# A change to a kernel

A Trainium2 kernel in raw Bass. Each change is traced through the code before it is run; then its result is given, and at the end why.

## The inputs

From the reference program:

~~~python
kernel_name = 'mk_prb_d1_jaxref_r8_8cc22e'
~~~

The reference program's inputs, by name, type and shape:

~~~text
L0_attn_x: float32 [32, 256, 128]
L0_attn_Wq: float32 [128, 128]
L0_attn_Wk: float32 [128, 128]
L0_attn_Wv: float32 [128, 256]
L0_attn_Wg: float32 [128, 256]
L0_attn_Wgk: float32 [128, 4]
L0_attn_bgk: float32 [4]
L0_attn_Wo: float32 [256, 128]
L0_attn_gnorm_w: float32 [64]
L0_ffn_gate_w: float32 [128, 8]
L0_ffn_w1: float32 [8, 128, 512]
L0_ffn_b1: float32 [8, 512]
L0_ffn_w2: float32 [8, 512, 128]
L0_ffn_b2: float32 [8, 128]
~~~

## The kernel

This version passes the check below. Parts that the changes do not touch are left out, as marked.

~~~python
from contextlib import ExitStack
import concourse.bass as bass
from concourse import mybir
ALU = mybir.AluOpType
ACT = mybir.ActivationFunctionType
AX = mybir.AxisListType
F32 = mybir.dt.float32
BF16 = mybir.dt.bfloat16
I32 = mybir.dt.int32
F32R = mybir.dt.float32r
P = 128
LN_EPS = 1e-5
RMS_EPS = 1e-5
GATE_NORM = 16.0
def turn(i, j, d, n):
    return i + (j + d) // n, (j + d) % n
def inside(i, j, d, n):
    return not isinstance(i, int) or 0 <= i * 2 + j + d < n
class Chain:
    def __init__(self, eng, sem, per_step):
        self.eng, self.sem, self.per_step = eng, sem, per_step
    def begin(self, step):
        self.base, self.n = step * self.per_step, 0
    def up(self, ins):
        ins.then_inc(self.sem, 1)
        self.n += 1
    def wait(self):
        self.eng.wait_ge(self.sem, self.base + self.n)
    def end(self):
        assert self.n == self.per_step
def build_layer(nc, x, Wq, Wk, Wv, Wg, Wgk, bgk, Wo, gnorm_w, gate_w, w1, b1, w2, b2, out):
    SEQS, SEQ, D = x.shape
    TOKENS = SEQS * SEQ
    TILES = TOKENS // P
    H = Wgk.shape[1]
# ... lines 36 to 38 left out
    EXP, _, FF = w1.shape
    FC = FF // P
    NL = EXP + H
    assert D == P and H * DK == P and SEQ == 2 * P and HV == 2 * P and FF == 4 * P
    GT = 4
# ... lines 44 to 47 left out
    LS = P // GT
    R = 8
    BLOCKS = TILES + EXP - 1
    TURNS = -(-BLOCKS // R)
# ... lines 52 to 57 stand in the diff
    TE = TILES * EXP
    TH = TILES * H
    KC = TE // P
# ... lines 61 to 68 stand in the diff
        def sb(name, shape, dt=F32):
            return ctx.enter_context(nc.sbuf_tensor(name, shape, dt))
        def ps(name, shape):
            return ctx.enter_context(nc.psum_tensor(name, shape, F32))
        def sem(name):
            return ctx.enter_context(nc.semaphore(name))
# ... lines 75 to 80 left out
        before = sb("before", [P, P], BF16)
# ... lines 82 to 86 left out
        ids = sb("ids", [P, TILES], I32)
# ... lines 88 to 99 left out
        wr_pad = sb("wr_pad", [P, LS])
        wo_raw = sb("wo_raw", [P, 2, D])
        wo_sb = sb("wo_sb", [P, 2, D])
        gn_col = sb("gn_col", [P, 1])
# ... lines 104 to 119 stand in the diff
        ex = sb("ex", [P, TILES, EXP])
        sumex = sb("sumex", [P, TILES])
# ... lines 122 to 137 left out
        nb_i = sb("nb_i", [EXP, P], I32)
        nb = sb("nb", [EXP, P], BF16)
        first_of = sb("first_of", [EXP, HT, EXP], BF16)
        up_to_e = sb("up_to_e", [EXP, EXP], BF16)
        ends = sb("ends", [P, EXP])
# ... lines 143 to 148 stand in the diff
        be = sb("be", [P, BLOCKS], I32)
        x_hi = [sb(f"x_hi{j}", [P, SEQ], F32R) for j in range(2)]
        x_lo = [sb(f"x_lo{j}", [P, SEQ], F32R) for j in range(2)]
        gcB = [sb(f"gcB{j}", [P, 2 * H, P]) for j in range(2)]
        E = [sb(f"E{j}", [P, 2, H * P]) for j in range(2)]
        qb = sb("qb", [P, 2, SEQ])
# ... lines 155 to 163 left out
        pr = sb("pr", [P, 2, H * P])
        sq = sb("sq", [P, 2, HV])
        ms = [sb(f"ms{j}", [P, 2 * H]) for j in range(2)]
        msn = [sb(f"msn{j}", [P, 2 * H]) for j in range(2)]
        rms = [sb(f"rms{j}", [P, 2 * H]) for j in range(2)]
# ... lines 169 to 182 stand in the diff
        psKS = ps("psKS", [P, 512])
        psA = ps("psA", [P, 2, 512])
        psO = ps("psO", [P, 512])
        psT = ps("psT", [P, 512])
        ps_terms = [psKS[:, 0:2 * HC], psT[:, P:P + 2 * HC]]
# ... lines 188 to 192 left out
        w_loaded = sem("w_loaded")
        gc_stored = [sem(f"gc_stored{a}") for a in range(2)]
# ... lines 195 to 201 stand in the diff
        dve_stats = sem("dve_stats")
        rstd_ready = sem("rstd_ready")
        xt_ps_ready = sem("xt_ps_ready")
        xT_copied = sem("xT_copied")
# ... lines 206 to 226 left out
        rows_made = sem("rows_made")
        blank_made = sem("blank_made")
# ... lines 229 to 231 left out
        band_made = sem("band_made")
        dve_late = sem("dve_late")
# ... lines 234 to 239 stand in the diff
        qk_ready = sem("qk_ready")
        vg_ready = sem("vg_ready")
# ... lines 242 to 262 left out
        res_ready = sem("res_ready")
# ... lines 264 to 266 left out
        sidx_ready = sem("sidx_ready")
        xgn_ready = sem("xgn_ready")
        xgT_ps_ready = sem("xgT_ps_ready")
        xgT_copied = sem("xgT_copied")
        w_copied = sem("w_copied")
# ... lines 272 to 282 stand in the diff
        ps_pair = [psA, psVG]
        block = ctx.enter_context(nc.Block(no_gpsimd_drain=True))
        @block.sync
        def _(sp):
            def load_x(g):
                sp.dma_start(x_all[:, g * GT:(g + 1) * GT, 0:D], x_t[:, g * GT:(g + 1) * GT, :]).then_inc(x_loaded[g], 16)
            for g in range(GROUPS - GT):
                load_x(g)
            sp.dma_start(bgk_bc[:], bgk.partition_broadcast(P)).then_inc(small_loaded, 16)
            for a in range(2):
                sp.dma_start(gn_col[a * DV:(a + 1) * DV, :], gnorm_w.rearrange("(d a) -> d a", a=1)).then_inc(small_loaded, 16)
            sp.dma_start(b1_rows[:], b1.rearrange("e (c f) -> (e c) f", f=P)).then_inc(small_loaded, 16)
            sp.dma_start(wo_raw[:], Wo.rearrange("(a p) d -> p a d", p=P)).then_inc(small_loaded, 16)
            for g in range(GROUPS - GT, GROUPS):
# ... lines 297 to 303 stand in the diff
                sp.wait_ge(act_decay, a * DECAY_N + 4)
                sp.dma_start(gc_rows[:, a, :], gcT[:, a, :]).then_inc(gc_stored[a], 16)
                sp.wait_ge(act_decay, a * DECAY_N + 5)
                sp.dma_start(eq_rows[:, a, :], eqT[:, a, :]).then_inc(eq_stored[a], 16)
            store_decays(0)
            sp.wait_ge(gc_stored[0], 16)
            def load_gc(i, j):
                s = i * 2 + j
                sp.dma_start(gcB[j][:].rearrange("p h t -> p (h t)"),
                             gc_dram[bass.ds(s * 2 * H, 2 * H), :].rearrange("r t -> (r t)").partition_broadcast(P)).then_inc(gcB_loaded[j], 16)
# ... lines 314 to 323 stand in the diff
            load_gc(0, 1)
            load_eq(0, 1)
            def step(i, j):
                s = i * 2 + j
# ... lines 328 to 335 stand in the diff
            sp.wait_ge(blank_made, 2)
            step(0, 0)
            clear(0)
            clear(1)
            step(0, 1)
            store_decays(1)
            clear(2)
            clear(3)
            step(1, 0)
            sp.dma_start(w1b[:, :, FF + FC:WB], b2.partition_broadcast(P)).then_inc(w_loaded, 16)
            step(1, 1)
            sp.wait_ge(gc_stored[1], 16)
            sp.wait_ge(eq_stored[1], 16)
            for j in range(2):
                for k in range(4):
                    clear(4 + j * 4 + k)
                step(2, j)
            with sp.Fori(3, 3 + EXP // 2) as i:
                for j in range(2):
# ... lines 355 to 393 stand in the diff
            def const(ins):
# ... lines 395 to 401 left out
            nc.gpsimd.memset(centre[:], 1.0 - 1.0 / D).then_inc(first_consts, 1)
            pool.wait_ge(first_consts, 4)
            nc.gpsimd.affine_select(out=centre[:], in_=centre[:], pattern=[[1, P]], compare_op=ALU.is_equal,
                                    fill=-1.0 / D, base=0, channel_multiplier=-1).then_inc(first_consts, 1)
            nc.gpsimd.memset(wr_pad[:], 0.0).then_inc(first_consts, 1)
# ... lines 407 to 413 stand in the diff
            const(nc.gpsimd.memset(neg_half_ident[:], -0.5))
# ... lines 415 to 437 left out
            const(nc.gpsimd.iota(ids[:], pattern=[[P, TILES]], base=0, channel_multiplier=1))
            const(nc.gpsimd.iota(rev_i[:], pattern=[[-1, EXP]], base=EXP, channel_multiplier=0))
# ... lines 440 to 446 stand in the diff
                pool.wait_ge(first_band, 1)
# ... lines 448 to 455 left out
            def rms_step(i, j):
                s = i * 2 + j
                pool.wait_ge(dve_ms, (s + 1) * MS_N)
                nc.gpsimd.tensor_tensor(rms[j][:], msn[j][:], neg_half[:, 0:2 * H], ALU.pow).then_inc(rms_ready, 1)
            def row_terms():
                pool.wait_ge(dve_stats, 2 * STATS_N)
# ... lines 462 to 478 stand in the diff
                if s >= 1:
                    if 2 <= s < SEQS:
                        pool.wait_ge(dve_on, s - 1)
                    if s == 1:
                        scale_logits()
                    rms_step(*divmod(s - 1, 2))
                if s == 2:
                    finish_band()
                if s == PLACE_FROM:
                    pool.wait_ge(dve_late, LATE)
# ... lines 489 to 515 stand in the diff
                for j in range(R):
                    scatter(i, j)
            for j in range(TAIL):
                scatter(TURNS - 1, j)
            for j in range(R):
                pool.wait_ge(scattered[j], (TURNS if j < TAIL else TURNS - 1) * 16)
        @block.tensor
        def _(pe):
            def transpose_x(g):
                pe.wait_ge(x_loaded[g], 16)
                if g >= 2:
                    pe.wait_ge(xT_copied, g - 1)
# ... lines 528 to 539 left out
            ps_lgT = [psO, psKS, psO, psO]
            ps_lg = [psT, psT, psT, psT]
            def logits(S):
                pe.wait_ge(xT_copied, (S + 1) * GT)
                if S == 0:
                    pe.wait_ge(wr_padded, 1)
                if S >= 2:
# ... lines 547 to 553 stand in the diff
                pe.wait_ge(lgT_copied, S + 1)
                if S >= 1:
                    pe.wait_ge(lg_copied, S)
                if S == 2:
# ... lines 558 to 563 left out
            def decay_sums(a):
# ... lines 565 to 570 left out
                nc.tensor.matmul(psT[:, 0:P], lnv[:].rearrange("p t h -> p (t h)"), neg_half_ident[:], start=False, stop=True).then_inc(pe_decay, 1)
# ... lines 572 to 715 left out
            def step(i, j, extra=None, ahead_of_outputs=None):
                first_keys(i, j)
                proj_qk(*turn(i, j, 1, 2))
                scores(i, j)
                project_out(*turn(i, j, -2, 2))
                if extra:
                    extra()
                proj_vg(*turn(i, j, 1, 2))
                state(i, j)
                if ahead_of_outputs:
# ... lines 726 to 732 stand in the diff
            transpose_x(0)
# ... lines 734 to 800 left out
            psY = [psA[:, 0, :], psA[:, 1, :]]
            def transpose_rows(i, j):
                b = i * R + j
                pe.wait_ge(xgn_ready, b + 1)
                if not (isinstance(i, int) and b < 2):
                    pe.wait_ge(xgT_copied, b - 1)
                nc.tensor.transpose(psXT[j % 2][:, 0:P], xgn[j % 4][:], ident[:]).then_inc(xgT_ps_ready, 1)
# ... lines 808 to 817 left out
            def layer2(i, j, e):
                b = i * R + j
                pe.wait_ge(gelu_done, b + 1)
# ... lines 821 to 827 stand in the diff
                                            start=(c == 0), stop=(c == FC - 1))
                last.then_inc(y_ready, 1)
            def expert_of(b):
                return pe.value_load(be[0:1, bass.ds(b, 1)], min_val=0, max_val=EXP - 1)
            def block_step(i, j):
                layer1(i, j)
                e = expert_of(i * R + j - 1)
# ... lines 835 to 841 stand in the diff
            pe.wait_ge(qe_ready, SEQS)
# ... lines 843 to 856 left out
            pe.wait_ge(res_ready, SEQS - 1)
# ... lines 858 to 869 left out
        def _(act):
# ... lines 871 to 873 left out
            act.dma_start(wk_sb[:], Wk).then_inc(proj_loaded, 16)
# ... lines 875 to 884 stand in the diff
                nc.scalar.copy(wr_pad[:, 0:NL], psVG[:, 1, 0:NL]).then_inc(wr_padded, 1)
            def w_high():
                act.wait_ge(w_centred, 1)
                nc.scalar.copy(w_hi[:, 0:2 * P], psQK[:, 0:2 * P]).then_inc(w_hi_ready, 1)
                nc.scalar.copy(w_hi[:, 2 * P:2 * P + HV], psVG[:, 0, 0:HV]).then_inc(w_hi_ready, 1)
                nc.scalar.activation(w_hi[:, 2 * P + HV:], psVG[:, 0, HV:2 * HV], ACT.Copy, scale=0.5).then_inc(w_hi_ready, 1)
            ps_lgT = [psO, psKS, psO, psO]
            def copy_lgT(S):
                act.wait_ge(lgT_ps_ready, S + 1)
                if S >= 2:
                    act.wait_ge(lg_ps_ready, S - 1)
                nc.scalar.copy(lgT[S % 2], ps_lgT[S][:]).then_inc(lgT_copied, 1)
            def copy_lg(S):
                act.wait_ge(lg_ps_ready, S + 1)
                n = GT * GT
                nc.scalar.copy(lg[:, S * n:(S + 1) * n, :].rearrange("p (g k) n -> p g k n", k=GT),
                               psT[:].rearrange("p (k g n) -> p g k n", g=GT, n=LS)[:, :, :, 0:NL]).then_inc(lg_copied, 1)
# ... lines 902 to 920 left out
            def copy_b1():
                act.wait_ge(pe_decay, 1)
                nc.scalar.copy(w1b[:, :, FF:FF + FC], psT[:, 3 * P:3 * P + EXP * FC].rearrange("p (e c) -> p e c", c=FC)).then_inc(b1_copied, 1)
# ... lines 924 to 927 left out
            def copy_qk(i, j):
# ... lines 929 to 933 left out
                if isinstance(i, int) and s in BY_HALVES:
                    for b in range(2):
                        nc.scalar.activation(qb[:, b, :], psQK[:, 0:SEQ], ACT.Identity, scale=qmask[:, b:b + 1])
                    nc.scalar.copy(kT, psQK[:, SEQ:2 * SEQ]).then_inc(qk_copied, 1)
                else:
                    nc.scalar.copy(qk_sb[:], psQK[:]).then_inc(qk_copied, 1)
            def tanh(i, j):
                s = i * 2 + j
                act.wait_ge(vg_ready, s + 1)
                if not (isinstance(i, int) and s == 0):
# ... lines 944 to 950 stand in the diff
                act.wait_ge(vg_ready, s + 1)
                if not (isinstance(i, int) and s < 2):
                    act.wait_ge(o_ready, s - 1)
                nc.scalar.copy(v_sb[j][:], psVG[:, :, 0:HV]).then_inc(v_copied, 1)
# ... lines 955 to 964 left out
            def square(i, j):
                s = i * 2 + j
                act.wait_ge(o_ready, s + 1)
                if not (isinstance(i, int) and s == 0):
                    act.wait_ge(dve_ms, (s - 1) * MS_N + 1)
                nc.scalar.activation(sq[:].rearrange("p k n -> p (k n)"), psO[:], ACT.Square).then_inc(sq_ready, 1)
            def copy_oT(i, j):
# ... lines 972 to 975 left out
                nc.scalar.copy(oT[:].rearrange("p a t -> p (a t)"), psT[:]).then_inc(oT_copied, 1)
            def copy_last_oT():
                act.wait_ge(oT_ps_ready, SEQS)
                act.wait_ge(wo_ready, SEQS - 1)
# ... lines 980 to 986 stand in the diff
                if inside(i, j, -1, SEQS):
                    square(*turn(i, j, -1, 2))
                if inside(i, j, -2, SEQS):
                    copy_oT(*turn(i, j, -2, 2))
                if inside(i, j, 1, SEQS):
                    exp_dec(*turn(i, j, 1, 2))
                    copy_qk(*turn(i, j, 1, 2))
                if aside:
                    aside()
                if inside(i, j, 1, SEQS):
                    tanh(*turn(i, j, 1, 2))
                    copy_v(*turn(i, j, 1, 2))
            copy_xT(0)
            pad_wr()
            act.wait_ge(xT_copied, 1)
# ... lines 1002 to 1083 left out
            def block_step(i, j):
                if not (isinstance(i, int) and i * R + j + 1 >= BLOCKS):
                    copy_rows(*turn(i, j, 1, R))
                gelu(i, j)
# ... lines 1088 to 1106 left out
        def _(dve):
# ... lines 1108 to 1113 left out
            def variances(a):
                half = slice(a * HT, (a + 1) * HT)
                c_stats.wait()
                c_stats.up(nc.vector.tensor_tensor(mdif[:, half], stats[:, half, 1], stats[:, half, 4], ALU.subtract))
                c_stats.up(nc.vector.scalar_tensor_tensor(vpe[:, half], stats[:, half, 2], D * LN_EPS, stats[:, half, 5], ALU.add, ALU.add))
                c_stats.wait()
                c_stats.up(nc.vector.scalar_tensor_tensor(msq[:, half], mdif[:, half], 0.25, mdif[:, half], ALU.mult, ALU.mult))
                c_stats.wait()
                c_stats.up(nc.vector.scalar_tensor_tensor(vpe[:, half], vpe[:, half], 1.0 / D, msq[:, half], ALU.mult, ALU.add))
                c_stats.up(nc.vector.tensor_tensor(msum[:, half], stats[:, half, 1], stats[:, half, 4], ALU.add))
                assert c_stats.n == (a + 1) * STATS_N
# ... lines 1125 to 1131 stand in the diff
                c.up(ins)
                if name:
                    assert ROUTE[name] == c.n, (name, c.n)
                c.wait()
# ... lines 1136 to 1139 left out
            def w_low():
                dve.wait_ge(w_hi_ready, 1)
                nc.vector.tensor_tensor(w_lo[:, 0:2 * P], psQK[:, 0:2 * P], w_hi[:, 0:2 * P].bitcast(F32), ALU.subtract).then_inc(w_split, 1)
                dve.wait_ge(w_hi_ready, 3)
                nc.vector.tensor_tensor(w_lo[:, 2 * P:2 * P + HV], psVG[:, 0, 0:HV], w_hi[:, 2 * P:2 * P + HV].bitcast(F32), ALU.subtract).then_inc(w_split, 1)
                nc.vector.scalar_tensor_tensor(w_lo[:, 2 * P + HV:], psVG[:, 0, HV:2 * HV], 0.5, w_hi[:, 2 * P + HV:].bitcast(F32), ALU.mult, ALU.subtract).then_inc(w_split, 1)
# ... lines 1146 to 1190 left out
            def read_slots():
                for n in range(2):
                    dve.wait_ge(slot_ready, n + 1)
                    half = slice(n * HT, (n + 1) * HT)
                    nc.vector.tensor_tensor(slot_f[:, half, :], psA[:, n, SEQ:2 * SEQ].rearrange("p (t e) -> p t e", e=EXP),
                                            onehot[:, half, :], ALU.mult).then_inc(slot_read, 1)
# ... lines 1197 to 1203 stand in the diff
                c_late.wait()
            def sum_exps():
# ... lines 1206 to 1216 stand in the diff
                    nc.vector.tensor_scalar(wo_sb[:, a, :], wo_raw[:, a, :], gn_col[:, 0:1], float(DV) ** 0.5, ALU.mult, ALU.mult).then_inc(wo_scaled, 1)
            def past_ends():
                late(nc.vector.tensor_tensor(isge[:], bc(iota_f[:, 0:BLOCKS].unsqueeze(2), [P, BLOCKS, EXP - 1]),
# ... lines 1220 to 1225 left out
            def mean_square(i, j):
# ... lines 1227 to 1230 left out
                c_ms.wait()
# ... lines 1232 to 1274 left out
            def normed(i, j):
# ... lines 1276 to 1280 left out
                nc.vector.tensor_tensor(on[:].rearrange("p k (h d) -> p (k h) d", d=DV), og[:].rearrange("p k (h d) -> p (k h) d", d=DV),
                                        bc(rms[j][:].unsqueeze(2), [P, 2 * H, DV]), ALU.mult).then_inc(dve_on, 1)
            def copy_state(i, j):
# ... lines 1284 to 1287 left out
                nc.vector.tensor_tensor(S_sb[:].rearrange("p (c n) -> p c n", c=2), bc(psKS[:, HV:HV + 2 * DV].unsqueeze(1), [P, 2, 2 * DV]),
                                        headmask[:].rearrange("p (c n) -> p c n", c=2), ALU.mult).then_inc(s_copied, 1)
            def make_gate(i, j):
# ... lines 1291 to 1293 left out
                nc.vector.scalar_tensor_tensor(gate[j][:], th[:], 1.0, psVG[:, :, HV:2 * HV], ALU.add, ALU.mult).then_inc(gate_ready, 1)
# ... lines 1295 to 1303 stand in the diff
                if inside(i, j, 0, SEQS):
                    make_gate(i, j)
                if inside(i, j, 2, SEQS):
                    split_lo(*turn(i, j, 2, 2))
                if inside(i, j, -1, SEQS):
                    mean_square(*turn(i, j, -1, 2))
                if aside:
                    aside()
                if inside(i, j, 0, SEQS):
                    probs(i, j)
                    decay_k(i, j)
                if behind_keys:
                    behind_keys()
                if inside(i, j, -1, SEQS):
                    gated(*turn(i, j, -1, 2))
                if inside(i, j, 1, SEQS):
                    scale_q(*turn(i, j, 1, 2))
                if inside(i, j, -1, SEQS):
                    normed(*turn(i, j, -1, 2))
                if inside(i, j, 0, SEQS):
                    copy_state(i, j)
                if read:
                    read()
                if inside(i, j, -2, SEQS):
                    residual(*turn(i, j, -2, 2))
                if behind:
                    behind()
# ... lines 1331 to 1384 left out
            step(1, 0, read=read_counts)
            step(1, 1, aside=sum_exps, read=read_totals, behind=expert_blocks)
            dve.wait_ge(act_decay, 2 * DECAY_N)
            step(2, 0, aside=weights, behind_keys=read_ends, behind=slots_to_positions)
# ... lines 1389 to 1395 stand in the diff
                for j in range(2):
# ... lines 1397 to 1403 stand in the diff
            def copy_w(i, j, e):
                b = i * R + j
                if isinstance(i, int) and b < 4:
# ... lines 1407 to 1430 stand in the diff
                if not (isinstance(i, int) and i * R + j + 3 >= BLOCKS):
# ... lines 1432 to 1438 stand in the diff
            make_gate(last, 1)
# ... lines 1440 to 1457 left out
            residual(last, 0)
# ... lines 1459 to 1469 stand in the diff
                    e = block_step(i, j, e)
# ... lines 1471 to 1486 stand in the diff
def kernel(**inputs):
# ... lines 1488 to 1493 left out
    for name in _INS:
        a = _np.ascontiguousarray(inputs[name])
        arrays[f"in_{name}_dram"] = a
        args.append(nc.dram_tensor(f"in_{name}_dram", a.shape, _mybir.dt.from_np(a.dtype), kind="ExternalInput").ap())
    shape = inputs["L0_attn_x"].shape
    args.append(nc.dram_tensor("out_0_dram", shape, _mybir.dt.float32, kind="ExternalOutput").ap())
# ... lines 1500 to 1502 left out
~~~

## The check

Each version is built for the chip and then run in the instruction-level simulator with its race detector on. The run must end, and the outputs must be finite and agree with the reference within bounds. A version can fail by a data race, a semaphore race, a deadlock, NaN or inf, wrong values, a read of memory that it has not written, or a refusal by the build. The simulator fills memory that was never written with NaN and refuses most reads of bytes that still belong to an earlier tile.

## Change 1, to the kernel above

~~~diff
--- before.py
+++ after.py
@@ -52,6 +52,8 @@
     TAIL = BLOCKS - (TURNS - 1) * R
     ROWS = TURNS * R
     XW = D + 4
+    XR = XW + D
+    XH = XR // 2
     CLEARS = 12
     BR = ROWS // CLEARS
     WB = FF + FC + D
@@ -61,8 +63,8 @@
     BAND = (2 * KC - 1) * P
     x_t = x.rearrange("s (k p) d -> p (s k) d", p=P)
     out_rows = out.rearrange("s n d -> (s n) d")
-    out_t = out.rearrange("s (k p) d -> p (s k) d", p=P)
-    sorted_dram = nc.dram_tensor("sorted_rows", [ROWS * P, XW], F32).ap()
+    sorted_dram = nc.dram_tensor("sorted_rows", [ROWS * P, XR], F32).ap()
+    half_rows = sorted_dram.rearrange("r (a c) -> (r a) c", a=2)
     gc_dram = nc.dram_tensor("decay_rows", [TH, P], F32).ap()
     eq_dram = nc.dram_tensor("decay_exp_rows", [TH, P], F32).ap()
     with ExitStack() as ctx:
@@ -104,16 +106,16 @@
         bgk_bc = sb("bgk_bc", [P, H])
         b1_rows = sb("b1_rows", [EXP * FC, P])
         w1b = sb("w1b", [P, EXP, WB])
-        xT_all = sb("xT_all", [P, SEQS, SEQ])
-        w2_sb = xT_all[:, 0:EXP * FC * D // SEQ, :].rearrange("p s n -> p (s n)").rearrange("p (e c d) -> p e c d", c=FC, d=D)
-        x_all = sb("x_all", [P, TILES, XW])
+        x_all = sb("x_all", [P, TILES, XR])
+        xT_all = x_all[:, :, XW:XR]
+        w2_sb = xT_all[:, 0:EXP * FC, :].rearrange("p (e c) d -> p e c d", c=FC)
         stats = sb("stats", [P, TILES, 6])
         msum = sb("msum", [P, TILES])
         neg_mean = sb("neg_mean", [P, TILES])
         mdif = sb("mdif", [P, TILES])
         msq = sb("msq", [P, TILES])
         vpe = sb("vpe", [P, TILES])
-        rstd = x_all[:, :, D + 2]
+        rstd = x_all[:, :, D]
         lg = sb("lg", [P, TILES, NL])
         lmax = sb("lmax", [P, TILES])
         d_all = sb("d_all", [P, TILES, EXP])
@@ -143,6 +145,8 @@
         slot_f = sb("slot_f", [P, TILES, EXP])
         pos = sb("pos", [P, TILES])
         pos_i = sb("pos_i", [P, TILES], I32)
+        half_f = sb("half_f", [P, 2, TILES - WHOLE])
+        half_i = sb("half_i", [P, 2, TILES - WHOLE], I32)
         blank = sb("blank", [P, BR, XW])
         isge = sb("isge", [P, BLOCKS, EXP - 1])
         be_f = sb("be_f", [P, BLOCKS])
@@ -169,14 +173,13 @@
         og = sb("og", [P, 2, HV])
         on = sb("on", [P, 2, HV])
         oT = sb("oT", [P, 4, P])
-        res = [sb(f"res{j}", [P, 2, D]) for j in range(2)]
         sidx = [sb(f"sidx{j}", [P, 1], I32) for j in range(R)]
-        xg = [sb(f"xg{j}", [P, XW]) for j in range(R)]
+        xg = [sb(f"xg{j}", [P, XR]) for j in range(R)]
         xgn = [sb(f"xgn{j}", [P, D]) for j in range(4)]
         xgT = [sb(f"xgT{j}", [P, P]) for j in range(2)]
         wbuf = [t[:].rearrange("p k n -> p (k n)")[:, 0:WB] for t in (gcB[0], gcB[1], E[0], E[1])]
         hid = [t[:].rearrange("p k (c n) -> p (k c) n", n=P) for t in (v_sb[0], th)]
-        yb = [sb(f"yb{j}", [P, D]) for j in range(2)]
+        yb = [pr[:].rearrange("p r n -> p (r n)")[:, j * D:(j + 1) * D] for j in range(R)]
         yw = [sb(f"yw{j}", [P, D]) for j in range(R)]
         psQK = ps("psQK", [P, 512])
         psVG = ps("psVG", [P, 2, 512])
@@ -195,7 +198,6 @@
         eq_stored = [sem(f"eq_stored{a}") for a in range(2)]
         eqB_loaded = [sem(f"eqB_loaded{j}") for j in range(2)]
         gcB_loaded = [sem(f"gcB_loaded{j}") for j in range(2)]
-        res_stored = [sem(f"res_stored{j}") for j in range(2)]
         xg_loaded = [sem(f"xg_loaded{j}") for j in range(R)]
         scattered = [sem(f"scattered{j}") for j in range(R)]
         pool_consts = sem("pool_consts")
@@ -234,6 +236,8 @@
         wo_scaled = sem("wo_scaled")
         sort_cleared = sem("sort_cleared")
         placed = sem("placed")
+        placed_low = sem("placed_low")
+        res_placed = sem("res_placed")
         w_split = sem("w_split")
         hi_ready = sem("hi_ready")
         lo_ready = sem("lo_ready")
@@ -272,11 +276,12 @@
         h_ready = sem("h_ready")
         gelu_done = sem("gelu_done")
         y_ready = sem("y_ready")
-        dve_y = sem("dve_y")
+        y_taken = sem("y_taken")
+        y_out = sem("y_out")
         STATS_N = HT + 5
         DECAY_N = 6
         W_LOADS = 1 + EXP * (1 + FC)
-        MS_N, Y_N = 2, 2
+        MS_N = 2
         LAST = SEQS - 1
         BY_HALVES = (0, 1, LAST)
         HEADS_IN_TURN = (2, 3, 0, 1)
@@ -297,7 +302,7 @@
                 load_x(g)
             cleared = sorted_dram.rearrange("(p a n) c -> p a n c", p=P, n=BR)
             def clear(k):
-                sp.dma_start(cleared[:, k:k + 1, :, :].rearrange("p a n c -> p (a n) c"), blank[:]).then_inc(sort_cleared, 16)
+                sp.dma_start(cleared[:, k:k + 1, :, 0:XW].rearrange("p a n c -> p (a n) c"), blank[:]).then_inc(sort_cleared, 16)
             gc_rows = gc_dram.rearrange("(a p) t -> p a t", p=P)
             eq_rows = eq_dram.rearrange("(a p) t -> p a t", p=P)
             def store_decays(a):
@@ -314,10 +319,6 @@
             def load_eq(i, j):
                 s = i * 2 + j
                 sp.dma_start(eqB[j][:], eq_dram[bass.ds((s * 2 + 1) * H, H), :].unsqueeze(1).to_broadcast([H, DK, P])).then_inc(eqB_loaded[j], 16)
-            def store_res(i, j):
-                s = i * 2 + j
-                sp.wait_ge(res_ready, s + 1)
-                sp.dma_start(out_t[:, bass.ds(s * 2, 2), :], res[j][:]).then_inc(res_stored[j], 16)
             load_gc(0, 0)
             sp.wait_ge(eq_stored[0], 16)
             load_eq(0, 0)
@@ -328,8 +329,6 @@
                 if inside(i, j, 2, SEQS):
                     sp.wait_ge(qe_ready, s + 1)
                     load_eq(i + 1, j)
-                if inside(i, j, -3, SEQS):
-                    store_res(*turn(i, j, -3, 2))
                 if inside(i, j, 2, SEQS):
                     sp.wait_ge(e_ready, s + 1)
                     load_gc(i + 1, j)
@@ -355,39 +354,34 @@
                     step(i, j)
                     e = bass.ds((i - 3) * 2 + j, 1)
                     sp.dma_start(w1b[:, e, 0:FF], w1[e, :, :].rearrange("e d f -> d e f")).then_inc(w_loaded, 16)
-            with sp.Fori(3 + EXP // 2, SEQS // 4 + 1) as i:
+            with sp.Fori(3 + EXP // 2, W2_FROM) as i:
                 for j in range(2):
                     step(i, j)
-            sp.wait_ge(hi_ready, EXP * FC * D // SEQ)
-            sp.wait_ge(lo_ready, EXP * FC * D // SEQ)
-            with sp.Fori(SEQS // 4 + 1, SEQS // 4 + 1 + EXP // 2) as i:
+            sp.wait_ge(placed_low, EXP * FC * 16)
+            with sp.Fori(W2_FROM, W2_FROM + EXP // 2) as i:
                 for j in range(2):
                     step(i, j)
-                    e = bass.ds((i - SEQS // 4 - 1) * 2 + j, 1)
+                    e = bass.ds((i - W2_FROM) * 2 + j, 1)
                     for c in range(FC):
                         sp.dma_start(w2_sb[:, e, c, :], w2[e, c * P:(c + 1) * P, :].rearrange("e f d -> f e d")).then_inc(w_loaded, 16)
-            with sp.Fori(SEQS // 4 + 1 + EXP // 2, SEQS // 2 - 1) as i:
+            with sp.Fori(W2_FROM + EXP // 2, SEQS // 2 - 1) as i:
                 for j in range(2):
                     step(i, j)
             def load_block(i, j):
                 b = i * R + j
-                if not (isinstance(i, int) and i == 0):
-                    sp.wait_ge(dve_y, (b - R + 1) * Y_N)
+                sp.wait_ge(y_out, b - R + 1)
                 sp.dma_start(xg[j][:], sorted_dram[bass.ds(b * P, P), :]).then_inc(xg_loaded[j], 16)
-            sp.wait_ge(placed, TILES * 16)
+            sp.wait_ge(placed, (TILES - EXP * FC) * 16)
             for j in range(R):
-                load_block(0, j)
-            for s in range(SEQS - 2, SEQS + 1):
-                step(s // 2, s % 2)
-            for s in range(SEQS - 2, SEQS):
-                store_res(s // 2, s % 2)
+                sp.dma_start(xg[j][:, 0:XH], sorted_dram[j * P:(j + 1) * P, 0:XH]).then_inc(xg_loaded[j], 16)
+            sp.wait_ge(res_placed, (TILES - WHOLE) * 16)
+            for j in range(R):
+                sp.dma_start(xg[j][:, XH:XR], sorted_dram[j * P:(j + 1) * P, XH:XR]).then_inc(xg_loaded[j], 16)
             with sp.Fori(1, TURNS - 1) as i:
                 for j in range(R):
                     load_block(i, j)
             for j in range(TAIL):
                 load_block(TURNS - 1, j)
-            for j in range(2):
-                sp.wait_ge(res_stored[j], SEQS // 2 * 16)
         @block.gpsimd
         def _(pool):
             c = [0]
@@ -407,7 +401,7 @@
             nc.gpsimd.memset(one_col[:], 1.0).then_inc(first_consts, 1)
             nc.gpsimd.memset(blank[:], 0.0).then_inc(blank_made, 1)
             pool.wait_ge(blank_made, 1)
-            nc.gpsimd.memset(blank[:, :, D + 1:D + 2], float(TOKENS)).then_inc(blank_made, 1)
+            nc.gpsimd.memset(blank[:, :, D + 3:D + 4], float(TOKENS)).then_inc(blank_made, 1)
             const(nc.gpsimd.iota(band_i[:], pattern=[[1, BAND]], base=-(KC - 1) * P + BAND, channel_multiplier=-1))
             const(nc.gpsimd.memset(upto[:], 1.0 / GATE_NORM))
             const(nc.gpsimd.memset(sixteenth[:], 1.0 / GATE_NORM))
@@ -440,7 +434,7 @@
             pool.wait_ge(pool_consts, c[0])
             const(nc.gpsimd.tensor_copy(iota_f[:], iota_i[:]))
             assert c[0] == POOL_CONSTS
-            nc.gpsimd.tensor_copy(x_all[:, :, D + 1], ids[:]).then_inc(rows_made, 1)
+            nc.gpsimd.tensor_copy(x_all[:, :, D + 3], ids[:]).then_inc(rows_made, 1)
             pool.wait_ge(proj_loaded, 4 * 16)
             nc.gpsimd.tensor_scalar(wq_sb[:], wq_sb[:], float(DK) ** -0.5, None, ALU.mult).then_inc(wq_scaled, 1)
             def finish_band():
@@ -462,17 +456,27 @@
                 pool.wait_ge(rstd_ready, 2)
                 nc.gpsimd.tensor_scalar(neg_mean[:], msum[:], -0.5, None, ALU.mult).then_inc(rows_made, 1)
                 pool.wait_ge(rows_made, 2)
-                nc.gpsimd.tensor_tensor(x_all[:, :, D + 3], neg_mean[:], rstd[:], ALU.mult).then_inc(rows_made, 1)
+                nc.gpsimd.tensor_tensor(x_all[:, :, D + 1], neg_mean[:], rstd[:], ALU.mult).then_inc(rows_made, 1)
             def scale_logits():
                 pool.wait_ge(dve_route, ROUTE["onehot"])
                 nc.gpsimd.tensor_tensor(d_all[:], d_all[:], rstd[:].unsqueeze(2).to_broadcast([P, TILES, EXP]), ALU.mult).then_inc(logits_scaled, 1)
             def place_rows(t):
                 pool.sem_inc(tick, 1)
-                nc.gpsimd.indirect_dma_start(out=sorted_dram, out_offset=bass.IndirectOffsetOnAxis(ap=pos_i[:, t:t + 1], axis=0),
-                                             in_=x_all[:, t, :], in_offset=None).then_inc(placed, 16)
+                if t < WHOLE:
+                    pool.wait_ge(res_ready, t // 2 + 1)
+                    nc.gpsimd.indirect_dma_start(out=sorted_dram, out_offset=bass.IndirectOffsetOnAxis(ap=pos_i[:, t:t + 1], axis=0),
+                                                 in_=x_all[:, t, :], in_offset=None).then_inc(placed_low if t < EXP * FC else placed, 16)
+                else:
+                    pool.wait_ge(dve_late, LATE + 6)
+                    nc.gpsimd.indirect_dma_start(out=half_rows, out_offset=bass.IndirectOffsetOnAxis(ap=half_i[:, 0, t - WHOLE:t - WHOLE + 1], axis=0),
+                                                 in_=x_all[:, t, 0:XH], in_offset=None).then_inc(placed, 16)
+            def place_res(t):
+                pool.wait_ge(res_ready, t // 2 + 1)
+                nc.gpsimd.indirect_dma_start(out=half_rows, out_offset=bass.IndirectOffsetOnAxis(ap=half_i[:, 1, t - WHOLE:t - WHOLE + 1], axis=0),
+                                             in_=x_all[:, t, XH:XR], in_offset=None).then_inc(res_placed, 16)
             def step(s):
-                t = placed_by(s - 1)
-                n = placed_by(s) - t
+                tiles = placed_in(s)
+                n = len(tiles)
                 if s == 0:
                     mask_dec(0, 0)
                     row_terms()
@@ -489,27 +493,29 @@
                     pool.wait_ge(rows_made, 3)
                     pool.wait_ge(sort_cleared, CLEARS * 16)
                 if n:
-                    place_rows(t)
+                    place_rows(tiles[0])
                 if n == 3:
-                    place_rows(t + 1)
+                    place_rows(tiles[1])
                 if s + 1 < SEQS:
                     if s >= 2:
                         pool.wait_ge(dve_on, s)
                     mask_dec(*divmod(s + 1, 2))
                 if n:
-                    place_rows(t + n - 1)
-            assert placed_by(SEQS) == TILES
+                    place_rows(tiles[-1])
+                if s * 2 - 6 >= WHOLE:
+                    place_res(s * 2 - 6)
+                    place_res(s * 2 - 5)
+            assert sorted(t for s in range(SEQS + 1) for t in placed_in(s)) == list(range(TILES))
             for s in range(SEQS + 1):
                 step(s)
+            for t in range(SEQS * 2 - 4, TILES):
+                place_res(t)
             def scatter(i, j):
                 b = i * R + j
-                pool.wait_ge(dve_y, (b + 1) * Y_N)
                 pool.wait_ge(sidx_ready, b + 1)
+                pool.wait_ge(y_out, b + 1)
                 nc.gpsimd.indirect_dma_start(out=out_rows, out_offset=bass.IndirectOffsetOnAxis(ap=sidx[j][:], axis=0),
-                                             in_=yw[j][:], in_offset=None, bounds_check=TOKENS - 1, oob_is_err=False,
-                                             compute_op=ALU.add).then_inc(scattered[j], 16)
-            for j in range(2):
-                pool.wait_ge(res_stored[j], SEQS // 2 * 16)
+                                             in_=yw[j][:], in_offset=None, bounds_check=TOKENS - 1, oob_is_err=False).then_inc(scattered[j], 16)
             for j in range(R):
                 scatter(0, j)
             for i in range(1, TURNS - 1):
@@ -547,7 +553,7 @@
                     pe.wait_ge(lgT_copied, S)
                 for q in range(GT):
                     g = S * GT + q
-                    last = nc.tensor.matmul(ps_lgT[S][q * LS:(q + 1) * LS, :], wr_pad[:], xT_flat[:, g * GT * P:(g + 1) * GT * P],
+                    last = nc.tensor.matmul(ps_lgT[S][q * LS:(q + 1) * LS, :].rearrange("p (k n) -> p k n", n=P), wr_pad[:], xT_all[:, g * GT:(g + 1) * GT, :],
                                             start=True, stop=True)
                 last.then_inc(lgT_ps_ready, 1)
             def logits_back(S):
@@ -726,7 +732,6 @@
                     ahead_of_outputs()
                 outputs(i, j)
                 transpose_on(*turn(i, j, -1, 2))
-            xT_flat = xT_all[:].rearrange("p s n -> p (s n)")
             pe.wait_ge(first_consts, 3)
             for a in range(8):
                 nc.tensor.matmul(psT[:, 0:P], ident[:], ident[:], start=True, stop=True)
@@ -821,7 +826,7 @@
                 if isinstance(i, int) and b < 2:
                     pe.wait_ge(p_ready, SEQS * 2)
                 else:
-                    pe.wait_ge(dve_y, (b - 2) * Y_N + 1)
+                    pe.wait_ge(y_taken, b - 1)
                 for c in range(FC):
                     last = nc.tensor.matmul(psY[j % 2][:, 0:D], hid[j % 2][:, c, :],
                                             w2_sb[:, bass.ds(e, 1), c, :].rearrange("p a d -> p (a d)"),
@@ -835,7 +840,7 @@
                 if not (isinstance(i, int) and i * R + j + 1 >= BLOCKS):
                     transpose_rows(*turn(i, j, 1, R))
                 layer2(*turn(i, j, -1, R), e)
-            pe.wait_ge(dve_late, LATE + 3)
+            pe.wait_ge(dve_late, LATE + 6)
             pe.wait_ge(w_loaded, W_LOADS * 16)
             first_keys(last, 1)
             scores_by_halves(last, 1)
@@ -875,10 +880,9 @@
             act.dma_start(wvg_sb[:, 0:HV], Wv).then_inc(proj_loaded, 16)
             act.dma_start(wvg_sb[:, HV:2 * HV], Wg).then_inc(proj_loaded, 16)
             act.preload_act_table_set("natural_log_exp_and_others")
-            xT_flat = xT_all[:].rearrange("p s n -> p (s n)")
             def copy_xT(g):
                 act.wait_ge(xt_ps_ready, g + 1)
-                nc.scalar.copy(xT_flat[:, g * GT * P:(g + 1) * GT * P], psA[:, g % 2, :]).then_inc(xT_copied, 1)
+                nc.scalar.copy(xT_all[:, g * GT:(g + 1) * GT, :], psA[:, g % 2, :].rearrange("p (k n) -> p k n", n=P)).then_inc(xT_copied, 1)
             def pad_wr():
                 act.wait_ge(wr_centred, 1)
                 act.wait_ge(first_consts, 6)
@@ -944,7 +948,7 @@
                     act.wait_ge(gate_ready, s)
                 for k in range(2):
                     last = nc.scalar.activation(th[:, k, :], psVG[:, k, HV:2 * HV], ACT.Tanh,
-                                                scale=x_all[:, bass.ds(s * 2 + k, 1), D + 2:D + 3].rearrange("p a d -> p (a d)"))
+                                                scale=x_all[:, bass.ds(s * 2 + k, 1), D:D + 1].rearrange("p a d -> p (a d)"))
                 last.then_inc(th_ready, 1)
             def copy_v(i, j):
                 s = i * 2 + j
@@ -980,7 +984,7 @@
                 nc.scalar.copy(oT[:].rearrange("p a t -> p (a t)"), psO[:]).then_inc(oT_copied, 1)
             def split_hi(i, j):
                 s = i * 2 + j
-                nc.scalar.copy(x_hi[j][:], xT_all[:, bass.ds(s, 1), :].rearrange("p a n -> p (a n)")).then_inc(hi_ready, 1)
+                nc.scalar.copy(x_hi[j][:].rearrange("p (k n) -> p k n", n=P), xT_all[:, bass.ds(s * 2, 2), :]).then_inc(hi_ready, 1)
             def step(i, j, aside=None):
                 if inside(i, j, 2, SEQS):
                     split_hi(*turn(i, j, 2, 2))
@@ -1125,7 +1129,7 @@
             def split_lo(i, j):
                 s = i * 2 + j
                 dve.wait_ge(hi_ready, s + 1)
-                nc.vector.tensor_tensor(x_lo[j][:], xT_all[:, bass.ds(s, 1), :].rearrange("p a n -> p (a n)"), x_hi[j][:].bitcast(F32), ALU.subtract).then_inc(lo_ready, 1)
+                nc.vector.tensor_tensor(x_lo[j][:].rearrange("p (k n) -> p k n", n=P), xT_all[:, bass.ds(s * 2, 2), :], x_hi[j][:].bitcast(F32).rearrange("p (k n) -> p k n", n=P), ALU.subtract).then_inc(lo_ready, 1)
             c = Chain(dve, dve_route, 0)
             c.begin(0)
             def then(ins, name=None):
@@ -1197,7 +1201,7 @@
             def positions():
                 dve.wait_ge(slot_read, 2)
                 then(nc.vector.tensor_reduce(pos[:], slot_f[:], AX.X, ALU.add), "all")
-            c_late = Chain(dve, dve_late, LATE + 3)
+            c_late = Chain(dve, dve_late, LATE + 6)
             c_late.begin(0)
             def late(ins):
                 c_late.up(ins)
@@ -1206,11 +1210,15 @@
                 dve.wait_ge(ex_ready, 1)
                 late(nc.vector.tensor_reduce(sumex[:], ex[:], AX.X, ALU.add))
             def weights():
-                late(nc.vector.reciprocal(x_all[:, :, D], sumex[:]))
+                late(nc.vector.reciprocal(x_all[:, :, D + 2], sumex[:]))
             def slots_to_positions():
                 read_slots()
                 positions()
                 late(nc.vector.tensor_copy(pos_i[:], pos[:]))
+            def half_positions():
+                for a in range(2):
+                    late(nc.vector.tensor_scalar(half_f[:, a, :], pos[:, WHOLE:TILES], 2.0, float(a), ALU.mult, ALU.add))
+                late(nc.vector.tensor_copy(half_i[:], half_f[:]))
             def scale_wo():
                 dve.wait_ge(small_loaded, SMALL * 16)
                 for a in range(2):
@@ -1295,9 +1303,7 @@
             def residual(i, j):
                 s = i * 2 + j
                 dve.wait_ge(wo_ready, s + 1)
-                if not (isinstance(i, int) and s < 2):
-                    dve.wait_ge(res_stored[j], i * 16)
-                nc.vector.tensor_tensor(res[j][:], psT[:, 0:2 * D].rearrange("p (k d) -> p k d", d=D), x_all[:, bass.ds(s * 2, 2), 0:D],
+                nc.vector.tensor_tensor(x_all[:, bass.ds(s * 2, 2), XW:XR], psT[:, 0:2 * D].rearrange("p (k d) -> p k d", d=D), x_all[:, bass.ds(s * 2, 2), 0:D],
                                         ALU.add).then_inc(res_ready, 1)
             def step(i, j, aside=None, behind_keys=None, read=None, behind=None):
                 s = i * 2 + j
@@ -1389,7 +1395,7 @@
             step(2, 1, aside=past_ends)
             step(3, 0, aside=count_past)
             step(3, 1, aside=block_experts)
-            step(4, 0)
+            step(4, 0, behind=half_positions)
             step(4, 1)
             c_late.end()
             with dve.Fori(5, SEQS // 2 - 1) as i:
@@ -1397,7 +1403,6 @@
                     step(i, j)
             last = SEQS // 2 - 1
             step(last, 0)
-            c_y = Chain(dve, dve_y, Y_N)
             psY = [psA[:, 0, :], psA[:, 1, :]]
             def expert_of(i, j):
                 return dve.value_load(be[0:1, bass.ds(i * R + j, 1)], min_val=0, max_val=EXP - 1)
@@ -1407,24 +1412,28 @@
                     dve.wait_ge(*[(e_ready, SEQS - 1), (e_ready, SEQS), (p_ready, SEQS * 2 - 2), (p_ready, SEQS * 2)][b])
                 else:
                     dve.wait_ge(gelu_done, b - 3)
+                    dve.wait_ge(y_taken, b - 3)
                 nc.vector.tensor_copy(wbuf[j % 4], w1b[:, bass.ds(e, 1), :].rearrange("p a n -> p (a n)")).then_inc(w_copied, 1)
             def norm_rows(i, j):
                 b = i * R + j
-                dve.wait_ge(xg_loaded[j], (i + 1) * 16)
+                dve.wait_ge(xg_loaded[j], 16 if isinstance(i, int) and i == 0 else (i + 2) * 16)
                 if not (isinstance(i, int) and b < 4):
                     dve.wait_ge(xgT_ps_ready, b - 3)
-                nc.vector.tensor_scalar(xgn[j % 4][:], xg[j][:, 0:D], xg[j][:, D + 2:D + 3], xg[j][:, D + 3:D + 4], ALU.mult, ALU.add).then_inc(xgn_ready, 1)
+                nc.vector.tensor_scalar(xgn[j % 4][:], xg[j][:, 0:D], xg[j][:, D:D + 1], xg[j][:, D + 1:D + 2], ALU.mult, ALU.add).then_inc(xgn_ready, 1)
+            def take(i, j):
+                b = i * R + j
+                dve.wait_ge(y_ready, b + 1)
+                if not (isinstance(i, int) and i == 0):
+                    dve.wait_ge(y_out, b - R + 1)
+                nc.vector.tensor_tensor(yb[j], psY[j % 2][:, 0:D], wbuf[j % 4][:, FF + FC:WB], ALU.add).then_inc(y_taken, 1)
             def weigh(i, j):
                 b = i * R + j
-                c_y.begin(b)
+                dve.wait_ge(xg_loaded[j], (i + 2) * 16)
                 if not (isinstance(i, int) and i == 0):
                     dve.wait_ge(scattered[j], i * 16)
-                nc.vector.tensor_copy(sidx[j][:], xg[j][:, D + 1:D + 2]).then_inc(sidx_ready, 1)
-                dve.wait_ge(y_ready, b + 1)
-                c_y.up(nc.vector.tensor_tensor(yb[j % 2][:], psY[j % 2][:, 0:D], wbuf[j % 4][:, FF + FC:WB], ALU.add))
-                c_y.wait()
-                c_y.up(nc.vector.tensor_scalar(yw[j][:], yb[j % 2][:], xg[j][:, D:D + 1], None, ALU.mult))
-                c_y.end()
+                nc.vector.tensor_copy(sidx[j][:], xg[j][:, D + 3:D + 4]).then_inc(sidx_ready, 1)
+                dve.wait_ge(y_taken, b + 1)
+                nc.vector.scalar_tensor_tensor(yw[j][:], yb[j], xg[j][:, D + 2:D + 3], xg[j][:, XW:XR], ALU.mult, ALU.add).then_inc(y_out, 1)
             def block_step(i, j, e):
                 if not (isinstance(i, int) and i * R + j + 3 >= BLOCKS):
                     copy_w(*turn(i, j, 3, R), e)
@@ -1432,7 +1441,9 @@
                     norm_rows(*turn(i, j, 3, R))
                 if j + 1 < R and not (isinstance(i, int) and i * R + j + 4 >= BLOCKS):
                     e = expert_of(*turn(i, j, 4, R))
-                weigh(i, j)
+                take(i, j)
+                if not (isinstance(i, int) and i == 0):
+                    weigh(*turn(i, j, -1, R))
                 return e
             dve.wait_ge(w_loaded, W_LOADS * 16)
             e0, e1 = expert_of(0, 0), expert_of(0, 1)
@@ -1459,11 +1470,14 @@
             norm_rows(0, 3)
             copy_w(0, 3, e)
             e = expert_of(0, 4)
-            weigh(0, 0)
+            take(0, 0)
             residual(last, 1)
-            e = block_step(0, 1, e)
-            for j in range(2, R):
+            done = 0
+            for j in range(1, R):
                 e = block_step(0, j, e)
+                while done < WEIGHED_BY[j]:
+                    weigh(0, done)
+                    done += 1
             with dve.Fori(1, TURNS - 1) as i:
                 e = expert_of(*turn(i, 0, 3, R))
                 for j in range(R):
@@ -1471,16 +1485,32 @@
             e = expert_of(TURNS - 1, 3)
             for j in range(TAIL):
                 e = block_step(TURNS - 1, j, e)
+            weigh(TURNS - 1, TAIL - 1)
 POOL_CONSTS = 27
 LATE = 3
 SMALL = 5
 SLOTS_AT = 4
 PLACE_FROM, PLACE_TO = 5, 29
+WHOLE = 54
+W2_FROM = 10
+WEIGHED_BY = [0, 0, 0, 0, 1, 3, 5, 7]
 def placed_by(s):
     n = 0
     for k in range(PLACE_FROM, min(s, PLACE_TO) + 1):
         n += 3 if k % 2 == 0 or k in (PLACE_FROM, PLACE_TO) else 2
     return n
+def placed_in(s):
+    whole, part = 0, WHOLE
+    for k in range(PLACE_FROM, s + 1):
+        tiles = []
+        for _ in range(placed_by(k) - placed_by(k - 1)):
+            if whole < min(WHOLE, (k - 2) * 2):
+                tiles.append(whole)
+                whole += 1
+            else:
+                tiles.append(part)
+                part += 1
+    return tiles if s >= PLACE_FROM else []
 ROUTE = {"az0": 4, "g0": 5, "gdiff0": 7, "az1": 15, "g1": 16, "onehot": 21, "gdiff1": 23, "count": 24, "nb": 27, "all": 29}
 _INS = ["L0_attn_x", "L0_attn_Wq", "L0_attn_Wk", "L0_attn_Wv", "L0_attn_Wg", "L0_attn_Wgk", "L0_attn_bgk", "L0_attn_Wo",
         "L0_attn_gnorm_w", "L0_ffn_gate_w", "L0_ffn_w1", "L0_ffn_b1", "L0_ffn_w2", "L0_ffn_b2"]
~~~

### Trace

1. The diff, in order.
- Sizes: adds XR and XH, and widens sorted_dram to XR. half_rows splits each row in two. out_t goes.
- x_all takes xT_all as columns XW:XR, with w2_sb inside it. The header columns become rstd, mean term, weight, id.
- half_f and half_i are new. res goes, xg widens, and yb becomes eight slices of pr.
- Semaphores: res_stored and dve_y go; placed_low, res_placed, y_taken and y_out arrive.
- SP: narrower clear, no store_res, w2 gated by placed_low, first xg loads in halves.
- Pool: the id moves to D+3. Rows are placed whole below tile 54 and in halves above it; the scatter no longer adds.
- PE and ACT: new views of xT_all, y_taken, LATE + 6.
- DVE: residual goes into x_all; half_positions, take and weigh are split.
- Constants: WHOLE, W2_FROM, WEIGHED_BY, placed_in.

2. Sizes. Four logits groups of 16 tiles give TILES = 64 and SEQS = 32. The dimensions fit H = 4 and HV = 256. `be`, KC and the w2 view are consistent with EXP = 8 and FC = 4. BLOCKS = 71, TURNS = 9, TAIL = 7, ROWS = 72. XW = 132, XR = 260, XH = 130. x_all gains 32 KiB and xT_all loses 32 KiB. xg gains 4 KiB; res and yb release 3 KiB; the half tables add 160 bytes. Growth is about 1.2 KiB, and the total cannot be formed from the printed lines.

3. Do the halves match their consumers? Columns 0:130 hold x, rstd (128) and the mean term (129), which is all norm_rows reads. Columns 130:260 hold the weight, the id and the residual sum. half_i holds 2*pos + a, and half_rows has 130-wide rows, so the addresses agree. Values below 18432 are exact in fp32.

4. Does placed_in cover every tile? k = 5 gives 0,1,2; k = 6 gives 3,4,5; k = 12 gives 18,19,20. k = 13 has limit 22 and gives 21,54; k = 14 gives 22,23,55. k = 18 gives 30,31,57; k = 28 gives 50,51,62; k = 29 gives 52,53,63. All 64 appear once. Can a placement block its own producer? At k = 14, tile 23 waits res_ready 12, that is residual(11) in DVE step 13. Pool has already passed rms_step for s = 13, which needs mean_square in DVE step 14. No cycle there.

5. w2 over xT_all: SP waits `placed_low, EXP * FC * 16` = 512, the total of tiles 0..31. These are complete in Pool step 18, and SP has already supplied loads through s = 21 before that wait. The full total proves that every source read ended. The residual that previously occupied those bytes was placed first, so this overwrite is ordered.

6. residual writes xT columns of sequence s after wo_ready s+1. split_hi and split_lo for s ran four steps earlier, and DVE itself waited on hi_ready. The logits readers feed route values that DVE consumed before. Other readers in left-out lines cannot be judged.

7. yb over pr: 8*128 = 1024 elements, exactly pr's row. take(0,0) waits y_ready 1. The Trainium skill's TensorE page says matmuls complete in program order. Whether outputs(last, 1) precedes layer2(0) stands in left-out lines. layer2(0) waits p_ready 64, covering the writes to pr.

8. Counts of weigh. WEIGHED_BY gives block 0 after j = 4, then 1,2, then 3,4, then 5,6. Block 7 comes in turn 1 at j = 0, through turn(1,0,-1,8) = (0,7). norm_rows(1,0), at j = 5, needs load 8, which waits y_out 1; it is available. norm_rows(1,2), at j = 7, needs y_out 3; five are done. In a middle turn the load for b+3 waits y_out b-4, and b-1 weighs are done. The last turn ends with weigh(8,6), block 70. late rises by three: LATE + 6 matches the chain.

9. xg_loaded[j] in turn 0: two DMAs of 16 each on one semaphore, from SP. norm_rows waits 16, weigh waits 32. Can the second DMA help satisfy the 16? The second is issued after `res_placed, (TILES - WHOLE) * 16`, which needs residual(last, 1). DVE places that after norm_rows(0,3), so j = 0..3 are safe. norm_rows(0,4) to (0,7) stand in block_step(0,1) to (0,4), after residual(last,1). For j = 4..7 nothing waits for the first DMA before the second goes out. The Trainium skill's DMA page says two DMAs in flight on one semaphore can fill one count, and one issuing queue gives no completion order. This is a possible semaphore race. In time, place_res of four tiles stands between, so the overlap is improbable but unordered.

10. Who writes columns XW:XR of pad rows? `clear` writes `cleared[:, k:k + 1, :, 0:XW]` from blank, so columns 0..131 only. place_rows and place_res write all 260 columns only at the 8192 token positions. sorted_dram has 72*128 = 9216 rows. The 71 blocks loaded hold 9088 rows, so at least 896 loaded rows are pads.

11. Are those bytes read? load_block reads `sorted_dram[bass.ds(b * P, P), :]` in full, and the first-turn loads read XH:XR. For a pad row, columns 132..259 come from DRAM that no instruction wrote. weigh then reads `xg[j][:, XW:XR]` and adds it into yw for those partitions. The scatter drops them, because id 8192 exceeds TOKENS - 1 with `oob_is_err=False`. The output therefore stays clean, yet the reads occur on every schedule. Previously every loaded column was covered by the clear.

12. Output coverage: each token row is scattered once with y times weight plus residual, so dropping the add is sound. weigh's operands (three SBUF tensors, a per-partition scalar) are legal for VectorE; take reads one PSUM tensor and one SBUF tensor.

13. Weighing. Two faults remain. The pad rows' residual columns are read without ever being written, certain on any schedule, by the sorted-row loads and then by weigh. The shared xg_loaded count for j = 4..7 is a possible race. The certain one ranks first. What could save the version is a check that tolerates copies of unwritten DRAM whose values are later discarded. The forecast is a failure on a read of never-written memory, with the semaphore race as the alternative.

Verdict before the run: it reads memory that it has not written, or goes out of bounds (chance of passing: 32 in 100).

### Result

The version failed with a semaphore race.

~~~text
SemaphoreRace: SP (I-460) increments semaphore 132:xg_loaded4 from 16 to 32 and is not ordered after DVE (I-7780)'s wait for it >= 16, which can be met by SP (I-451) (incremented it to 16) and also by this update: on hardware the wait may pass after either.
~~~

## Trying a fix

Step 9 found it: xg_loaded4 is block 4, I-451 its XH half, I-460 its XH:XR half, I-7780 the wait of norm_rows. The second halves need their own semaphore; one waited at its full total also covers block 7, weighed inside the Fori.

~~~diff
--- before.py
+++ after.py
@@ -200,4 +200,5 @@
         gcB_loaded = [sem(f"gcB_loaded{j}") for j in range(2)]
         xg_loaded = [sem(f"xg_loaded{j}") for j in range(R)]
+        xg_rest = sem("xg_rest")
         scattered = [sem(f"scattered{j}") for j in range(R)]
         pool_consts = sem("pool_consts")
@@ -377,5 +378,5 @@
             sp.wait_ge(res_placed, (TILES - WHOLE) * 16)
             for j in range(R):
-                sp.dma_start(xg[j][:, XH:XR], sorted_dram[j * P:(j + 1) * P, XH:XR]).then_inc(xg_loaded[j], 16)
+                sp.dma_start(xg[j][:, XH:XR], sorted_dram[j * P:(j + 1) * P, XH:XR]).then_inc(xg_rest, 16)
             with sp.Fori(1, TURNS - 1) as i:
                 for j in range(R):
@@ -1417,5 +1418,5 @@
             def norm_rows(i, j):
                 b = i * R + j
-                dve.wait_ge(xg_loaded[j], 16 if isinstance(i, int) and i == 0 else (i + 2) * 16)
+                dve.wait_ge(xg_loaded[j], (i + 1) * 16)
                 if not (isinstance(i, int) and b < 4):
                     dve.wait_ge(xgT_ps_ready, b - 3)
@@ -1429,5 +1430,6 @@
             def weigh(i, j):
                 b = i * R + j
-                dve.wait_ge(xg_loaded[j], (i + 2) * 16)
+                if isinstance(i, int) and i == 0:
+                    dve.wait_ge(xg_rest, R * 16)
                 if not (isinstance(i, int) and i == 0):
                     dve.wait_ge(scattered[j], i * 16)
~~~

Each xg_loaded[j] now rises once per turn, and load_block waits for y_out, which follows that block's norm_rows. The eight second halves reach 128 only when all have landed, and weigh(0, 0) waits for that. One more semaphore is used, and nothing waits in a circle. The larger risk is the fault of steps 10 and 11: pad rows' columns XW:XR are still loaded without being written, which may now show. Chance of passing: 60 in 100.

The patched version produced NaN or inf.

~~~text
NonfiniteError: sorted_rows has 10624 nan elements, 31.92307692307692%
~~~

### A second try, on top of the first

The first fault is gone: no semaphore race is reported, and one that it hid now shows, that of steps 10 and 11. The message finds 10624 nan elements, 31.92 percent, in a read of sorted_rows. One block load is 128 * 260 = 33280 elements, and 10624 = 83 * 128: 83 pad rows, each with the D = 128 columns XW:XR unwritten. The change widened sorted_dram to XR but made clear write only 0:XW, while load_block and the XH:XR loads read up to XR. Those columns of pad rows need a write before any placement. A second DMA in clear, from the zero columns 0:D of blank, supplies it without the 3 KiB per partition of a wider blank. The gate in Pool must then count both DMAs of every clear.

~~~diff
--- before.py
+++ after.py
@@ -305,4 +305,5 @@
             def clear(k):
                 sp.dma_start(cleared[:, k:k + 1, :, 0:XW].rearrange("p a n c -> p (a n) c"), blank[:]).then_inc(sort_cleared, 16)
+                sp.dma_start(cleared[:, k:k + 1, :, XW:XR].rearrange("p a n c -> p (a n) c"), blank[:, :, 0:D]).then_inc(sort_cleared, 16)
             gc_rows = gc_dram.rearrange("(a p) t -> p a t", p=P)
             eq_rows = eq_dram.rearrange("(a p) t -> p a t", p=P)
@@ -493,5 +494,5 @@
                     pool.wait_ge(dve_late, LATE)
                     pool.wait_ge(rows_made, 3)
-                    pool.wait_ge(sort_cleared, CLEARS * 16)
+                    pool.wait_ge(sort_cleared, 2 * CLEARS * 16)
                 if n:
                     place_rows(tiles[0])
~~~

All 260 columns of all 9216 rows are now written before the first placement, since Pool waits for 24 * 16 = 384, the total of both DMAs of twelve clears. The id sits in column 131, so columns 0:D of blank are zero and pad rows stay finite. No memory is added on chip. A wait on sort_cleared in a left-out line would be short, which is unlikely; a later fault in the weighing or the scatter could still be hidden. Chance of passing: 84 in 100.

The patched version passed the check.

The run confirms both patches together; neither race nor nan is reported, and the patched version was not run on a chip. Both faults are cured. The price is that `weigh(0, 0)` waits for eight second halves where its own would do, and the narrower clear is given up: two DMAs per `clear` cover every column. That no left-out line waits on `sort_cleared` was a guess, called "unlikely" to fail.

## Why change 1 failed

The rule of the race: a wait for a count has to be ordered before any increment that it does not count, or that increment has to come after the counted ones. Neither held between the two halves. The Trainium skill's DMA page adds that increments of two DMAs in flight on one semaphore can mix to fill a count before the first has fully landed. A chip could thus normalise stale header or x columns, so harm is possible there (not run). The original kernel made one load per slot and turn, each later one behind `dve_y`.

The rule of the second fault is the check's: memory never written holds NaN, and a load of it fails even where the scatter would drop the rows. Before the change, rows and `blank` were both XW wide, so `clear` wrote every column that a load reads. By the code, the bounds check keeps those pad rows out of the output. So the second patch removes a real read of unwritten memory, but the rows that reach `out` are the same with and without it; only the first patch removes a fault that could change them.

The trace in hindsight. Step 9 found the pair, with the right slots 4 to 7. Step 13 then ranked it second as "a possible race", and step 9 called the overlap "improbable". Timing was taken to matter, but the checker asks only for order. Step 9 also blurs the last tiles: of the four, only 62 and 63 wait for `residual(last, 1)`; 60 and 61 wait for `residual(last, 0)`. Step 4 lists two Pool steps wrongly: at k = 12 the limit is (12 - 2) * 2 = 20, so `placed_in` gives 18, 19, 54, and k = 13 gives 20, 21. All 64 tiles still appear once, so its conclusion stands.

Steps 10 and 11 were right about the pad rows, and the first try's run bears them out: the check does not tolerate the load of unwritten columns. Only the order of the reports was misjudged, since the race showed first. The first try's forecast named this remaining risk but left it unmended, so it took the second try.

To carry over. When one load is split in two, check whether both parts raise the same semaphore. If they do, the second part's increment must be ordered after every wait for the first count, or after the increments that those waits count. A pair ordered in neither way is a full finding, however far apart the two seem in time. When a row is widened, check that its initial clear, or another write, covers the new columns wherever padding is loaded, even if the values are later dropped.
